# A change to a kernel

A Trainium2 kernel in raw Bass. Each change is traced through the code before it is run; then its result is given, and at the end why.

## The inputs

From the reference program:

~~~python
kernel_name = 'mk_early_fusion_d2_tok_img1024_r4_a2dd02'
~~~

The reference program's inputs, by name, type and shape:

~~~text
x: float32 [16, 3, 96, 96]
txt: float32 [16, 128, 256]
L0_tok_g1: float32 [768]
L0_tok_b1: float32 [768]
L0_tok_W_mlp: float32 [768, 256]
L0_tok_b_mlp: float32 [256]
L0_tok_g2: float32 [256]
L0_tok_b2: float32 [256]
L0_attn_w_qkv: float32 [256, 768]
L0_attn_w_proj: float32 [256, 256]
L0_attn_q_gamma: float32 [16]
L0_attn_q_beta: float32 [16]
L0_attn_k_gamma: float32 [16]
L0_attn_k_beta: float32 [16]
L0_ffn_w_gate: int32 [768, 256]
L0_ffn_w_up: int32 [768, 256]
L0_ffn_w_down: int32 [256, 768]
L1_attn_Wq: float32 [256, 256]
L1_attn_Wk: float32 [256, 256]
L1_attn_Wv: float32 [256, 256]
L1_attn_Wo: float32 [256, 256]
L1_attn_bo: float32 [256]
L1_attn_ln_gamma: float32 [256]
L1_attn_ln_beta: float32 [256]
L1_ffn_w1: float32 [1024, 256]
L1_ffn_b1: float32 [1024]
L1_ffn_w2: float32 [256, 1024]
L1_ffn_b2: float32 [256]
~~~

## The kernel

This version passes the check below. Parts that the changes do not touch are left out, as marked.

~~~python
from contextlib import ExitStack
import concourse.bass as bass
from concourse import mybir
ALU = mybir.AluOpType
ACT = mybir.ActivationFunctionType
F32 = mybir.dt.float32
F16 = mybir.dt.float16
I32 = mybir.dt.int32
AX = mybir.AxisListType
P = 128
EPS = 1e-5
EPS_TOK = -1e-5
WS = 64.0
def fused_block(nc, x, txt, tok_g1, tok_b1, tok_w, tok_bias, tok_g2, tok_b2, w_qkv, w_proj, q_gamma, q_beta,
# ... lines 15 to 17 left out
    _, ST, D = txt.shape
# ... lines 19 to 21 left out
    NI = GH * GW
    S = NI + ST
    N = B * S
    T = 2 * S
    NT = N // T
    SH = S // 2
    DH = q_gamma.shape[0]
    H = D // DH
    HC = P // DH
    JJ = HC // 2
# ... lines 32 to 36 left out
    K0 = F0 // P
    F1 = w1.shape[0]
    K1 = F1 // P
    NS = 2 * H
    UPS = 2 * 2 * 6
    PR = 4
    assert D == 256 and KD == 2 and DH == 16 and SH <= P and T <= 512 and N % T == 0 and NT % 2 == 0
    with ExitStack() as ctx:
        def sb(name, shape, dt=F32, scope=ctx):
            return scope.enter_context(nc.sbuf_tensor(name, shape, dt))
        def ps(name, shape, dt=F32, scope=ctx):
            return scope.enter_context(nc.psum_tensor(name, shape, dt))
# ... lines 49 to 56 left out
        three_halves = sb("three_halves", [P, SH])
        vec1 = sb("vec1", [P, 4, KD])
        b1_sb = sb("b1_sb", [P, K1])
        spread_in = sb("spread_in", [P, 4, SH])
# ... lines 61 to 67 left out
        lnw |= {k: sb("ln_" + k, [P, 2 * SH]) for k in ("ve", "rstd", "t")}
        lnw["wide"] = sb("ln_wide", [P, 2, 4, SH])
        wqkv = [sb(f"wqkv{i}", [P, KD, 3 * D], F16) for i in range(2)]
        wpro = [sb(f"wpro{i}", [P, KD, D], F16) for i in range(2)]
        PAD = P - SH
        qs_flat = [[sb(f"qs{i}{h}", [P, H // 2 * T + PAD], F16) for h in range(2)] for i in range(2)]
        ks_flat = [sb(f"ks{i}", [P, H // 2 * T + PAD], F16) for i in range(2)]
        qs = [[q[:, 0:H // 2 * T].rearrange("p (n t) -> p n t", t=T) for q in pair] for pair in qs_flat]
        ks = [k[:, 0:H // 2 * T].rearrange("p (n t) -> p n t", t=T) for k in ks_flat]
        vp = [sb(f"vp{i}", [SH, 2, 2, H // 2, 2, 32]) for i in range(2)]
# ... lines 78 to 109 left out
        def widen(e, wide, r):
            return e.tensor_tensor(wide, spread_in[:, :, :], r.unsqueeze(1).to_broadcast([P, 4, SH]), ALU.mult)
        class Norm:
# ... lines 113 to 153 left out
            def pe_var(self, pe, n):
                pe.wait_ge(self.s["ln_sq"], n + 1)
                pe.wait_ge(self.s["ln_xc"], n + 1)
                for c in range(KD):
                    for k in range(4):
                        m = pe.matmul(self.bank[32 * k:32 * k + 32, 0:SH], ones_d[:, 0:32], self.w["sq"][:, c, k * SH:(k + 1) * SH],
                                      start=(c == 0), stop=(c == KD - 1))
                m.then_inc(self.s["ln_var"], 1)
            def dve_ve(self, v, n):
# ... lines 163 to 166 left out
                m = v.tensor_scalar(self.w["ve"][:, 0:SH], self.bank[:, 0:SH], -0.5, -0.5 * EPS, ALU.mult, ALU.add)
                if self.twice:
                    m = v.tensor_scalar(self.w["ve"][:, SH:2 * SH], self.bank[:, 0:SH], -0.5 * (1.0 + EPS), -0.5 * EPS * EPS, ALU.mult, ALU.add)
                m.then_inc(self.s["ln_ve"], 1)
            def dve_guess(self, v, n):
                w = slice(0, 2 * SH if self.twice else SH)
# ... lines 173 to 177 left out
            def steps(self, e, n, part=range(3)):
                w = slice(0, 2 * SH if self.twice else SH)
# ... lines 180 to 182 left out
            def wide(self, e, n, f):
                e.wait_ge(self.s["ln_root"], self.NR * n + self.NR - (2 if self.twice else 1))
                widen(e, self.w["wide"][:, f, :, :], self.w["rstd"][:, f * SH:(f + 1) * SH]).then_inc(self.s["ln_root"], 1)
# ... lines 186 to 221 left out
            def act_affine(self, a, n):
                a.wait_ge(self.s["ln_x2"], n + 1)
                for c in range(KD):
                    m = a.activation(self.w["xn"][:, c, :], self.w["xn"][:, c, :], ACT.Identity, scale=vec1[:, 1, c:c + 1], bias=vec1[:, 2, c:c + 1])
# ... lines 226 to 247 left out
        gain = sb("gain", [P, 2, DH], scope=ph)
# ... lines 249 to 255 left out
        pb = [ps(f"pb{i}", [P, 512], scope=ph) for i in range(8)]
# ... lines 257 to 265 left out
        spread = [sb(f"lns_{k}", [P, NT, SH], scope=ph) for k in ("ve", "rstd")]
# ... lines 267 to 273 left out
        with nc.allow_non_contiguous_dma(reason="small vectors"), nc.Block() as block:
            @block.sync
            def _(sp):
# ... lines 277 to 279 left out
                for i, v in enumerate((q_gamma, k_gamma)):
                    sp.dma_start(gain[:, i, :], v.rearrange("(a d) -> a d", a=1).to_broadcast([P, DH])).then_inc(s["gain"], 16)
# ... lines 282 to 294 left out
                for i, v in enumerate((q_beta, k_beta)):
                    for h in range(HC):
                        sp.dma_start(beta[h * DH:(h + 1) * DH, i:i + 1], v.rearrange("(p a) -> p a", a=1)).then_inc(s["w_in"], 16)
                sp.wait_ge(s["w_in"], 16 * (5 + 2 * HC))
            @block.gpsimd
            def _(p):
# ... lines 301 to 311 left out
                p.memset(head_mean[:, :, :], 1.0 / DH).then_inc(s["cst"], 1)
                p.wait_ge(s["cst"], 11)
                for j in range(4):
                    p.affine_select(out=heads[j], in_=heads[j], compare_op=ALU.is_ge, fill=0.0,
                                    base=32 * DH * j, pattern=[[HC * DH, 4], [1, P]], channel_multiplier=-DH).then_inc(s["cst"], 1)
                p.affine_select(out=head_mean[:, :, :], in_=head_mean[:, :, :], compare_op=ALU.is_ge, fill=0.0,
                                base=0, pattern=[[HC * DH, 4], [-DH, 32]], channel_multiplier=1).then_inc(s["cst"], 1)
                p.wait_ge(s["cst"], 16)
                for j in range(4):
                    p.affine_select(out=heads[j], in_=heads[j], compare_op=ALU.is_ge, fill=0.0,
                                    base=DH - 1 - 32 * DH * j, pattern=[[-HC * DH, 4], [-1, P]], channel_multiplier=DH).then_inc(s["cst"], 1)
                p.affine_select(out=head_mean[:, :, :], in_=head_mean[:, :, :], compare_op=ALU.is_ge, fill=0.0,
                                base=DH - 1, pattern=[[-HC * DH, 4], [DH, 32]], channel_multiplier=-1).then_inc(s["cst"], 1)
# ... lines 325 to 329 left out
                for k in range(4):
                    hb = head_back[:, k, :].rearrange("p (h d) -> p h d", d=DH)
                    p.tensor_tensor(hb, hb, gain[:, k // 2, :].unsqueeze(1).to_broadcast([P, HC, DH]), ALU.mult).then_inc(s["cst"], 1)
                p.wait_ge(s["cst"], 28)
                n = 0
                for par in range(2):
                    for buf, r0, r9 in ((qs[par][0], 32, 64), (qs[par][0], 64, P), (qs[par][1], 0, 64), (qs[par][1], 96, P),
                                        (ks[par], 32, 64)):
# ... lines 338 to 342 left out
                    p.memset(ks[par][96:P, :, :], 1.0).then_inc(s["zero_q"], 1)
                    n += 1
                p.wait_ge(s["zero_q"], n)
                p.memset(vp[1][:, :, :, :, :, :], 1.0).then_inc(s["zero_q"], 1)
# ... lines 347 to 349 left out
                p.affine_select(out=quarter[:, :], in_=quarter[:, :], compare_op=ALU.is_ge, fill=0.0,
                                base=-DH, pattern=[[-32, 4]], channel_multiplier=1).then_inc(s["half"], 1)
# ... lines 352 to 356 left out
            @block.vector
            def _(v):
                for par in range(2):
                    for buf in (*qs_flat[par], ks_flat[par]):
# ... lines 361 to 366 left out
                v.memset(vp[0][:, :, :, :, :, :], 1.0).then_inc(s["zero"], 1)
# ... lines 368 to 393 left out
                w3 = raw_qkv[:, :, 0:2 * D].rearrange("p c (h d) -> p c h d", d=DH)
# ... lines 395 to 398 left out
                v.tensor_scalar(wmean[:, :, :], wmean[:, :, :], 1 / DH, None, ALU.mult).then_inc(s["wm"], 1)
                v.wait_ge(s["wm"], 2)
                for c in range(KD):
                    m = v.tensor_tensor(w3[:, c], w3[:, c], wmean[:, c, :].unsqueeze(2).to_broadcast([P, 2 * H, DH]), ALU.subtract)
# ... lines 403 to 456 left out
            @block.scalar
            def _(a):
# ... lines 459 to 462 left out
                a.activation(wqkv[0][:, :, 2 * D:], raw_qkv[:, :, 2 * D:], ACT.Copy, scale=WS).then_inc(s["wcp"], 1)
                a.activation(wpro[0][:, :, :], raw_proj[:, :, :], ACT.Copy, scale=WS).then_inc(s["wcp"], 1)
                for b in range(B):
                    a.wait_ge(s["ttr"], b + 1)
                    a.activation(hT[:, :, b * S + NI:(b + 1) * S],
                                 pb[6 + b % 2][:, 0:KD * ST].rearrange("p (c t) -> p c t", c=KD), ACT.Copy).then_inc(s["h_txt"], 1)
                a.wait_ge(s["wc"], 1)
                a.activation(wqkv[0][:, :, 0:2 * D], raw_qkv[:, :, 0:2 * D], ACT.Copy, scale=WS).then_inc(s["wcp"], 1)
# ... lines 471 to 482 left out
            @block.tensor
            def _(pe):
# ... lines 485 to 527 left out
                pe.wait_ge(s["h_img"], 2)
                for q in range(NT):
                    lns[q].pe_mean(pe, q)
                    if q:
                        lns[q - 1].pe_var(pe, q - 1)
                lns[NT - 1].pe_var(pe, NT - 1)
                pe.wait_ge(s["bcast"], 1)
                for q in range(NT):
# ... lines 536 to 542 stand in the diff
        qkh = sb("qkh", [P, 4, T], F16)
        qkl = sb("qkl", [P, 4, T], F16)
        pr = sb("pr", [SH, PR, JJ, T])
        far = sb("far", [P, 2, 2, S])
        nd = sb("nd", [P, 2, 2, S])
        rden = sb("rden", [P, 2, S])
        rown = sb("rown", [P, 2, S])
        on = sb("on", [P, KD, T])
# ... lines 551 to 553 left out
        qve = sb("qve", [P, SH])
        qnt = sb("qnt", [P, SH])
        qrs = sb("qrs", [P, SH])
        qwide = sb("qwide", [P, 4, SH])
        mx = sb("mx", [SH, 2, 2, H])
        ml = sb("ml", [SH, 2, 2, 2, H], F16)
        mt = sb("mt", [2 * H, 2, S], F16)
# ... lines 561 to 566 left out
        piece = lambda at, n, dt=F32: r1[:, at * T:(at + n) * T].bitcast(dt).rearrange("p (n t) -> p n t", t=T)
        g_hid, g_act, g_hh, g_hl = piece(0, 3), piece(3, 2), piece(5, 3, F16), piece(8, 3, F16)
        p_hid, p_hf, p_upd, p_hh, p_hl = piece(0, 2), piece(2, 2), piece(4, 2), piece(6, 2, F16), piece(8, 2, F16)
        p_ot = r1[0:SH, 10 * T:10 * T + 4 * D].rearrange("p (q d) -> p q d", d=D)
# ... lines 571 to 578 left out
        class Attention:
            def __init__(self, layer, earlier=None, before=None):
                self.layer = layer
                self.first = layer == 0
                self.earlier = earlier
                self.before = before
                self.NP = 3 if self.first else 4
                self.KR = 64 + self.NP * DH
# ... lines 587 to 595 stand in the diff
                self.s = semaphores("qk", "qc", "qhi", "qlo", "qout", "kout", "stk", "v", "vp", "sc", "ex", "av",
                                    "far", "nd", "rd", "rown", "on", "ohi", "olo", "pj", "h", *own)
                self.ln = Norm(bank[0], False, before=before)
            def qk_bank(self, a, k):
                return int(k != 1) if not self.first and a < 2 else k % 2
            def v_bank(self, b, bb):
                return 1 if not self.first and b == 0 else 1 - bb
            def settled(self, e):
                o = self.earlier.s
# ... lines 605 to 610 stand in the diff
                    pe.wait_ge(s["prep"], 4)
                    pe.wait_ge(self.before.s["ln_hi"], a + 1)
                    pe.wait_ge(self.before.s["ln_lo"], a + 1)
                claim(pe, b, s["qc"], 4 * a + k + 1)
                n = 0
                for wi, xi in ((0, xh), (1, xh), (0, xl)):
                    for c in range(KD):
                        m = pe.matmul(bank[b][:, 0:T], wqkv[wi][:, c, k * P:(k + 1) * P], xi[:, c, tile_cols(a)], start=(n == 0), stop=(n == 5))
                        n += 1
                m.then_inc(s["qk"], 1)
            def qvar(self, pe, a):
# ... lines 622 to 624 left out
                for k in range(4):
                    for j in range(4):
                        m = pe.matmul(bank[1][32 * j:32 * j + 32, 0:SH], head_mean[:, k, :], qsq[:, k, j * SH:(j + 1) * SH],
# ... lines 628 to 638 left out
            def maxima(self, pe, b, u):
                s, par = self.s, b % 2
                bb, qt, hh, p0, n = self.unit(u)
# ... lines 642 to 645 left out
                for x in range(n):
                    q0 = (p0 + x) * T + bb * S + qt * SH
                    m = pe.matmul(self.maxb[u % 2][:, x * S:(x + 1) * S], qs_flat[par][hh][0:self.KR, q0:q0 + P],
                                  ks[par][0:self.KR, p0 + x, bb * S:(bb + 1) * S], start=True, stop=True)
                m.then_inc(s["mm"], 1)
            def turn_maxima(self, pe, b, bb):
# ... lines 652 to 654 left out
                for qt in range(2):
                    m = pe.transpose(bank[1].bitcast(F16)[0:2 * H, qt * SH:(qt + 1) * SH],
                                     ml[:, bb, qt, :, :].rearrange("p a b -> p (a b)"), ident16[0:SH, 0:SH])
                m.then_inc(s["mt"], 1)
            def values(self, pe, b, bb, kt):
                s, to = self.s, self.v_bank(b, bb)
                if kt == 0:
                    claim(pe, to, s["vp"], 4 * b + 2 * bb + 2)
                n = 0
                for xi, wi in ((xh, 0), (xh, 1), (xl, 0)):
                    for c in range(KD):
                        m = pe.matmul(bank[to][0:SH, kt * D:(kt + 1) * D], xi[:, c, bass.ds(b * T + bb * S + kt * SH, SH)],
                                      wqkv[wi][:, c, 2 * D:3 * D], start=(n == 0), stop=(n == 5))
                        n += 1
                if kt:
                    m.then_inc(s["v"], 1)
            def scores(self, pe, i, g, bank_free=None):
                s, par = self.s, i % 2
                t, jj = g // 4, g % 4
                bb, c, hh = t // 4, t // 2 % 2, t % 2
                if g % H == 0:
                    if self.first:
                        pe.wait_ge(s["mrow"], 64 * (2 * i + bb + 1))
                    elif g == 0:
                        pe.wait_ge(s["stk"], 256 * (i + 1))
                if bank_free:
                    pe.wait_ge(*bank_free)
                if NS * i + g >= self.ER:
# ... lines 683 to 714 stand in the diff
                claim(pe, 1 - k, s["h" if self.first else "up"], 2 * l + k + 1)
                n = 0
                for wi, oi in ((0, oh), (1, oh), (0, ol)):
                    for c in range(KD):
                        m = pe.matmul(bank[1 - k][:, 0:T], wpro[wi][:, c, k * P:(k + 1) * P], oi[:, c, :], start=(n == 0), stop=(n == 5))
                        n += 1
                m.then_inc(s["pj"], 1)
            def norm_mean(self, pe, l):
# ... lines 723 to 740 left out
            def copy_qk(self, act, a, k):
# ... lines 742 to 745 left out
                scale = 1 / WS if self.first else (0.5 * DH ** -0.5 if k < 2 else 1.0)
                act.activation(qc[:, k, :], bank[self.qk_bank(a, k)][:, 0:T], ACT.Copy, scale=scale).then_inc(s["qc"], 1)
# ... lines 748 to 752 left out
                act.wait_ge(s["qa" if self.first else "qc"], 4 * a + k + 1)
                if a:
                    act.wait_ge(s[("qout", "kout")[k // 2]], 32 * a)
                act.activation(qkh[:, k, :], qc[:, k, :], ACT.Copy).then_inc(s["qhi"], 1)
            def exponentials(self, act, i, g):
                s = self.s
                t, jj = g // 4, g % 4
                if self.first:
# ... lines 761 to 767 stand in the diff
            def copy_values(self, act, b, bb):
                s, par = self.s, b % 2
                act.wait_ge(s["v"], 2 * b + bb + 1)
                if bb == 0 and b >= 2:
                    act.wait_ge(s["av"], 8 * (b - 1))
                src = bank[self.v_bank(b, bb)][0:SH, :].rearrange("p (t g h d) -> p (t g) h d", t=2, h=2, d=DH)
                dst = vp[par][:, bb, :, :, :, :].rearrange("p t g h d -> p (t g) h d")
                for hh in range(2):
                    act.activation(dst[:, :, hh, hh * DH:(hh + 1) * DH], src[:, :, hh, :], ACT.Copy,
                                   scale=1 / WS if self.first else 1.0).then_inc(s["vp"], 1)
            def far_halves(self, act, i, n):
                s, c = self.s, n % 2
                act.wait_ge(s["av"], 8 * i + 2 * n + 2)
                if 4 * i + n - 1 > 0:
                    act.wait_ge(s["nd"], 4 * i + n - 1)
                for y in range(2):
                    act.activation(far[:, c, 1 - y, :], self.avb[c][:, y * S:(y + 1) * S], ACT.Copy, scale=half_hi[:, 0:1]).then_inc(s["far"], 1)
            def update1(self, act, l, k):
# ... lines 786 to 789 left out
                act.activation(upd[:, k, :], bank[1 - k][:, 0:T], ACT.Identity, scale=0.1, bias=bo01[:, k:k + 1]).then_inc(s["up"], 1)
            def high_out(self, act, i, n):
# ... lines 792 to 796 left out
                act.activation(oh[:, c, bb * S:(bb + 1) * S], on[:, c, bb * S:(bb + 1) * S], ACT.Copy).then_inc(s["ohi"], 1)
# ... lines 798 to 806 left out
            def q_variance(self, v, a):
# ... lines 808 to 811 left out
                v.tensor_scalar(qve[:, :], bank[1][:, 0:SH], -0.5, -0.5 * EPS, ALU.mult, ALU.add).then_inc(s["qve"], 1)
# ... lines 813 to 825 left out
            def reduce_maxima(self, v, b, u):
                s = self.s
                bb, qt, hh, p0, n = self.unit(u)
                v.wait_ge(s["mm"], UPS * b + u + 1)
                v.tensor_reduce(mx[:, bb, qt, 8 * hh + p0:8 * hh + p0 + n],
                                self.maxb[u % 2][0:SH, 0:n * S].rearrange("p (h k) -> p h k", h=n), AX.X, ALU.max).then_inc(s["mx"], 1)
# ... lines 832 to 840 left out
            def copy_maxima(self, v, b, bb):
                s = self.s
                v.wait_ge(s["mt"], 2 * b + bb + 1)
                if b:
                    v.wait_ge(s["mrow"], 64 * (2 * b + bb - 1))
                v.tensor_copy(mt[:, bb, :], bank[1].bitcast(F16)[0:2 * H, 0:S]).then_inc(s["mtc"], 1)
            def clip(self, v, i, g):
                s = self.s
                t, jj = g // 4, g % 4
# ... lines 850 to 856 stand in the diff
                v.wait_ge(s["far"], 8 * i + 2 * n + 2)
                if 4 * i + n - 1 > 0:
                    v.wait_ge(s["on"], 4 * i + n - 1)
                v.scalar_tensor_tensor(out=nd[:, c, :, :], in0=self.avb[c][:, 0:2 * S].rearrange("p (y q) -> p y q", y=2),
# ... lines 861 to 866 stand in the diff
                if i:
                    v.wait_ge(s["olo"], 4 * i + n - 3)
                v.tensor_tensor(on[:, c, bb * S:(bb + 1) * S], nd[:, c, 0, :], rown[:, c, :], ALU.mult).then_inc(s["on"], 1)
            def update(self, v, l, k):
                s = self.s
                if self.first:
                    v.wait_ge(s["pj"], 2 * l + k + 1)
                    v.scalar_tensor_tensor(out=hT[:, k, tile_cols(l)], in0=bank[1 - k][:, 0:T], scalar=1 / WS, in1=hT[:, k, tile_cols(l)],
# ... lines 875 to 891 left out
            def low_out(self, p, i, n):
# ... lines 893 to 895 left out
                p.tensor_tensor(ol[:, c, bb * S:(bb + 1) * S], on[:, c, bb * S:(bb + 1) * S], oh[:, c, bb * S:(bb + 1) * S],
                                ALU.subtract).then_inc(s["olo"], 1)
            def leave(self, sp, a):
                s, par = self.s, a % 2
                nstk = 16 * 2 * 2 * self.NP
                for x in range(2):
# ... lines 902 to 904 left out
                    for part, src in enumerate((qkh, qkl)):
                        sp.dma_start(self.bounce[par, part, 2 * x:2 * x + 2].rearrange("k p t -> p k t"),
                                     src[:, 2 * x:2 * x + 2, :]).then_inc(s[("qout", "kout")[x]], 16)
            def stack(self, sp, b):
                s, par = self.s, b % 2
                for x in range(2):
                    sp.wait_ge(s[("qout", "kout")[x]], 32 * (b + 1))
                    if b >= 2:
                        sp.wait_ge(s["sc"], NS * (b - 1))
                    for part in range(self.NP):
                        low = ((0, 1, 0, 1), (0, 0, 1, 1))[x][part]
                        for hh in range(2):
                            src = self.bounce[par, low, 2 * x:2 * x + 2].rearrange("c (j h d) t -> h d (c j) t", h=2, d=DH)[hh]
                            dst = ks[par] if x else qs[par][hh]
                            r = 64 * hh + DH * part
                            sp.dma_start(dst[r:r + DH, :, :], src).then_inc(s["stk"], 16)
            def maxima_rows(self, sp, b, bb):
                s, par = self.s, b % 2
                sp.wait_ge(s["mtc"], 2 * b + bb + 1)
                for hh in range(2):
                    for part in range(2):
                        r = self.KR + part
                        sp.dma_start(qs[par][hh][r:r + 1, :, bb * S:(bb + 1) * S],
                                     mt[H * part + 8 * hh:H * part + 8 * hh + 8, bb, :]).then_inc(s["mrow"], 16)
# ... lines 929 to 932 left out
            def pe_step(self, pe, i, g, score_free=None, sum_free=None):
                a, b, l = i + 2, i + 1, i - 1
                has_a, has_b, w = a < NT, b < NT, self.when(i)
                self.scores(pe, i, g, score_free)
                self.weighted_at(pe, i, g, sum_free)
# ... lines 938 to 955 left out
                    self.norm_mean(pe, l)
                if i and g == self.SPREAD:
                    self.norm_var(pe, l)
                if self.first and has_b and g == 21:
                    self.turn_maxima(pe, b, 0)
                if self.first and has_a and 22 <= g < 26:
                    self.qbc(pe, a, g - 22)
            def act_step(self, act, i, g):
# ... lines 964 to 973 stand in the diff
                if i and g == 5 + self.LAG:
                    self.high_out(act, l, 3)
                if has_b and g in (w["VAL"] + 1, w["VAL"] + 3):
                    self.copy_values(act, b, (g - w["VAL"] - 1) // 2)
                if g in (15, 23, 31):
                    self.high_out(act, i, (g - 15) // 8)
                if i and g == self.MEAN + 2:
                    self.ln.act_square(act, l)
# ... lines 982 to 987 left out
            def dve_step(self, v, i, g):
                a, b, l = i + 2, i + 1, i - 1
                has_a, has_b = a < NT, b < NT
                if not self.first:
                    self.clip(v, i, g)
                if self.first and has_b and 8 <= g < 8 + UPS:
                    self.reduce_maxima(v, b, g - 8)
                if self.first and i == 0 and g < 6:
                    self.reduce_maxima(v, 0, 3 * UPS // 4 + g)
                    if g == 5:
# ... lines 998 to 1009 stand in the diff
                    self.ln.dve_center(v, l)
                if i and g == self.SPREAD:
                    self.ln.dve_ve(v, l)
                    self.ln.dve_guess(v, l)
                if self.first and has_a and g == 11:
                    self.q_variance(v, a)
                if self.first and has_b and g == 21:
                    self.copy_maxima(v, b, 0)
# ... lines 1018 to 1054 left out
        class Gated:
            M, UR, DN, HI, HD = K0, 2, 3, 6, 3
            Q = 1 / 127.0
            NB = 3 * KD * K0 // 4
            def __init__(self, att):
                self.att = att
                self.s = semaphores("w_in", "cast", "turn", "wt", "up", "act", "hid", "hh", "hl", "dn", "h")
# ... lines 1062 to 1087 left out
            def up(self, pe, i, m):
# ... lines 1089 to 1092 left out
                if n0 == 1:
                    pe.wait_ge(self.att.s["ex"], NS * NT)
                if n0 >= self.UR:
                    pe.wait_ge(s["hid"], n0 - self.UR + 1)
# ... lines 1097 to 1107 left out
            def down(self, pe, i, m):
                s = self.s
                pe.wait_ge(s["hl"], self.M * i + m + 1)
                for k in range(KD):
                    if m == 0:
                        if i:
                            pe.wait_ge(s["h"], 2 * i + k - 1)
                        else:
                            pe.wait_ge(self.att.s["nd"], 4 * NT - 1 + k)
# ... lines 1117 to 1145 left out
            def silu(self, act, i, m):
                s, n0 = self.s, self.M * i + m
                act.wait_ge(s["up"], n0 + 1)
                if n0 >= 2:
                    act.wait_ge(s["hid"], n0 - 1)
                act.activation(g_act[:, m % 2, :], bank[2 + 2 * (m % self.UR)][:, 0:T], ACT.Silu, scale=self.Q).then_inc(s["act"], 1)
            def high(self, act, i, m):
                s, n0 = self.s, self.M * i + m
                act.wait_ge(s["hid"], n0 + 1)
                if n0 >= self.HI:
                    act.wait_ge(s["dn"], n0 - self.HI + 1)
                act.activation(g_hh[:, m, :], g_hid[:, m % self.HD, :], ACT.Copy).then_inc(s["hh"], 1)
# ... lines 1158 to 1168 left out
            def hidden(self, v, i, m):
# ... lines 1170 to 1173 left out
                v.scalar_tensor_tensor(out=g_hid[:, m % self.HD, :], in0=bank[3 + 2 * (m % self.UR)][:, 0:T], scalar=self.Q,
                                       in1=g_act[:, m % 2, :], op0=ALU.mult, op1=ALU.mult).then_inc(s["hid"], 1)
# ... lines 1176 to 1204 left out
            def low(self, p, i, m):
                s, n0 = self.s, self.M * i + m
                p.wait_ge(s["hh"], n0 + 1)
# ... lines 1208 to 1216 left out
        class Plain:
# ... lines 1218 to 1220 left out
            def __init__(self, gated, att):
                self.gated, self.att = gated, att
                self.s = semaphores("w_in", "alpha", "sign", "turn", "wt", "up", "hid", "hh", "hl", "dn", "h", "upd", "tr", "ot", "out")
            def sp_load(self, sp):
                g = self.gated.s
                for key in ("hid", "hl", "dn"):
                    sp.wait_ge(g[key], K0 * NT)
# ... lines 1228 to 1254 left out
            def act_turn(self, act, b):
                act.wait_ge(self.s["turn"], b + 1)
                if b == 0:
                    act.wait_ge(self.gated.s["dn"], K0 * NT)
                act.activation(wt[:, 4 * b:4 * b + 4, :], bank[1][:, :].rearrange("p (n q) -> p n q", q=P), ACT.Copy).then_inc(self.s["wt"], 1)
            def up(self, pe, i, m):
                s, n0 = self.s, self.M * i + m
                if n0 == 0:
                    pe.wait_ge(s["wt"], self.NB)
                    pe.wait_ge(self.att.s["cl"], NS * NT)
                if n0 >= self.UR:
                    pe.wait_ge(s["hid"], n0 - self.UR + 1)
# ... lines 1267 to 1276 left out
            def down(self, pe, i, m):
                s = self.s
                pe.wait_ge(s["hl"], self.M * i + m + 1)
                for k in range(KD):
                    if m == 0:
                        if i:
                            pe.wait_ge(s["upd"], 2 * i + k - 1)
                        else:
                            pe.wait_ge(self.att.s["nd"], 4 * NT - 1 + k)
# ... lines 1286 to 1289 left out
            def turn_out(self, pe, l):
                s = self.s
                pe.wait_ge(s["h"], 2 * l + 2)
                for q in range(4):
                    if q % 2 == 0:
                        claim(pe, q // 2, s["ot"], 2 * l + q // 2 + 1)
                    for k in range(KD):
                        mm = pe.transpose(bank[q // 2][0:SH, (q % 2) * D + k * P:(q % 2) * D + (k + 1) * P],
                                          p_hf[:, k, q * SH:(q + 1) * SH], ident[:, :])
# ... lines 1299 to 1306 left out
            def gelu(self, act, i, m):
# ... lines 1308 to 1314 left out
                act.activation(p_hid[:, m % 2, :], bank[2 + m % self.UR][:, 0:T], ACT.Gelu, scale=alpha1[:, m:m + 1],
                               bias=b1_sb[:, m:m + 1]).then_inc(s["hid"], 1)
            def copy_out(self, act, l, half):
# ... lines 1318 to 1321 left out
                act.activation(p_ot[:, 2 * half:2 * half + 2, :], bank[half][0:SH, :].rearrange("p (q d) -> p q d", q=2), ACT.Copy).then_inc(s["ot"], 1)
# ... lines 1323 to 1326 left out
            def high(self, v, i, m):
                s, n0 = self.s, self.M * i + m
                v.wait_ge(s["hid"], n0 + 1)
                if n0 >= self.HR:
                    v.wait_ge(s["dn"], n0 - self.HR + 1)
                v.tensor_copy(p_hh[:, m % self.HR, :], p_hid[:, m % 2, :]).then_inc(s["hh"], 1)
# ... lines 1333 to 1347 left out
            def low(self, p, i, m):
                s, n0 = self.s, self.M * i + m
                p.wait_ge(s["hh"], n0 + 1)
# ... lines 1351 to 1353 left out
            def sp_out(self, sp, l):
                s = self.s
                rows = out.rearrange("b s d -> (b s) d")[l * T:(l + 1) * T, :].rearrange("(q p) d -> p q d", p=SH)
                sp.wait_ge(s["ot"], 2 * l + 2)
                sp.dma_start(rows[0:80], p_ot[0:80, :, :]).then_inc(s["out"], 16)
                sp.dma_start(rows[80:SH], p_ot[80:SH, :, :]).then_inc(s["out"], 16)
        Attention.BACK = 11
        att0 = Attention(0)
        ffn0 = Gated(att0)
        att1 = Attention(1, att0, ffn0.ln)
        ffn1 = Plain(ffn0, att1)
        att0.MEAN, att0.SPREAD = 16, 26
        att1.MEAN, att1.SPREAD = 15, 27
        LAST = NT - 1
        with nc.allow_non_contiguous_dma(reason="rows of a head"), nc.Block() as block:
            @block.tensor
            def _(pe):
                for a in range(2):
# ... lines 1372 to 1374 left out
                    if a == 0:
                        for bb in range(2):
                            for kt in range(2):
                                att0.values(pe, 0, bb, kt)
                    for k in range(4):
                        att0.qbc(pe, a, k)
                for u in range(UPS // 2):
                    att0.maxima(pe, 0, u)
                att0.turn_maxima(pe, 0, 0)
                for u in range(UPS // 2, 3 * UPS // 4):
                    att0.maxima(pe, 0, u)
                for i in range(NT):
                    for g in range(NS):
# ... lines 1388 to 1400 stand in the diff
                        if i == 1 and m == 0:
                            att0.norm_mean(pe, LAST)
                        if i == 1 and m == 2:
                            att0.norm_var(pe, LAST)
                        if i == 1 and m == 5:
                            att0.norm_back(pe, LAST)
                        if (i, m) in ((2, 2), (3, 2), (4, 2), (4, 3)):
                            att1.turn_weights(pe, i - 2 + m - 2)
                        if i == 5 and m in (1, 2, 3):
                            for k in ((0,), (1, 2), (3,))[m - 1]:
                                att1.qk(pe, 0, k)
                        if (i, m) in ((5, 4), (6, 1)):
                            for kt in range(2):
                                att1.values(pe, 0, i - 5, kt)
                        if i == 6 and m in (2, 3, 4):
                            for k in ((0, 1), (2,), (3,))[m - 2]:
# ... lines 1417 to 1423 stand in the diff
                            if g < 3:
                                ffn0.down(pe, LAST, 3 + g)
                            if g == 0:
                                ffn0.norm_back2(pe, LAST - 2)
                            if g == 1:
                                ffn0.norm_var(pe, LAST - 1)
                            if g == 5:
                                ffn0.norm_mean(pe, LAST)
                            if g == 8:
                                ffn0.norm_back(pe, LAST - 1)
                            if g == 10:
                                ffn0.norm_back2(pe, LAST - 1)
                            if g == 11:
                                ffn0.norm_var(pe, LAST)
                            if g == 16:
                                ffn0.norm_back(pe, LAST)
                            if g == 18:
# ... lines 1441 to 1453 stand in the diff
                        if i == 1 and m == 1:
                            att1.norm_mean(pe, LAST)
                        if i == 1 and m == 5:
                            att1.norm_var(pe, LAST)
                        if i == 2 and m == 2:
                            att1.norm_back(pe, LAST)
                for m in range(K1 - ffn1.DN, K1):
                    ffn1.down(pe, LAST, m)
                ffn1.turn_out(pe, LAST)
            @block.scalar
            def _(act):
# ... lines 1465 to 1472 left out
                for i in range(NT):
                    for g in range(NS):
# ... lines 1475 to 1477 left out
                for i in range(NT):
                    for m in range(K0):
                        ffn0.act_slot(act, i, m)
                        if (i, m) == (0, 0):
                            att0.far_halves(act, LAST, 3)
# ... lines 1483 to 1504 left out
                for i in range(NT):
# ... lines 1506 to 1508 left out
                    for g in range(NS):
                        att1.act_step(act, i, g)
                        if i == 0:
                            if g == 0:
                                ffn0.high(act, LAST, K0 - 1)
# ... lines 1514 to 1525 left out
                for i in range(NT):
                    for m in range(K1):
                        ffn1.act_slot(act, i, m)
                        if (i, m) == (0, 0):
                            att1.far_halves(act, LAST, 3)
# ... lines 1531 to 1542 left out
            @block.vector
            def _(v):
# ... lines 1545 to 1552 left out
                att0.copy_maxima(v, 0, 0)
                for u in range(UPS // 2, 3 * UPS // 4):
                    att0.reduce_maxima(v, 0, u)
                for i in range(NT):
                    for g in range(NS):
                        att0.dve_step(v, i, g)
                for i in range(NT):
                    for m in range(K0):
# ... lines 1561 to 1566 stand in the diff
                        if (i, m) == (1, 0):
                            att0.ln.dve_center(v, LAST)
                        if (i, m) == (1, 2):
                            att0.ln.dve_ve(v, LAST)
                            att0.ln.dve_guess(v, LAST)
                        if i == 1 and m in (3, 4, 5):
                            att0.ln.steps(v, LAST, range(m - 3, m - 2))
                        if (i, m) == (2, 0):
# ... lines 1575 to 1579 left out
                for i in range(NT):
                    for g in range(NS):
# ... lines 1582 to 1605 left out
                            if g == 16:
                                ffn0.ln.dve_scale(v, LAST)
                            if g == 18:
                                ffn0.ln.dve_scale2(v, LAST)
                        if i in (1, 2) and g == 4:
                            ffn1.dve_scales(v, i - 1)
                for i in range(NT):
                    for m in range(K1):
# ... lines 1614 to 1619 stand in the diff
                        if (i, m) == (1, 0):
                            att1.update(v, LAST, 1)
                        if (i, m) == (1, 1):
                            att1.ln.dve_center(v, LAST)
                        if (i, m) == (1, 5):
                            att1.ln.dve_ve(v, LAST)
                            att1.ln.dve_guess(v, LAST)
                        if (i, m) in ((1, 6), (1, 7), (2, 0)):
# ... lines 1628 to 1631 left out
            @block.gpsimd
            def _(p):
# ... lines 1634 to 1641 left out
                for i in range(NT):
                    for m in range(K0):
# ... lines 1644 to 1651 left out
                        if i == 2 and m in (1, 3):
                            p.wait_ge(ffn0.s["hl"], K0 * i + m + 1)
# ... lines 1654 to 1681 left out
            @block.sync
# ... lines 1683 to 1729 left out
~~~

## The check

Each version is built for the chip and then run in the instruction-level simulator with its race detector on. The run must end, and the outputs must be finite and agree with the reference within bounds. A version can fail by a data race, a semaphore race, a deadlock, NaN or inf, wrong values, a read of memory that it has not written, or a refusal by the build. The simulator fills memory that was never written with NaN and refuses most reads of bytes that still belong to an earlier tile. The race detector takes semaphore waits and drains, with what follows from them, as order. Queue order serves between TensorE's matmuls and transposes, except in the row-tile case below; on another engine it does not order a compute instruction's write after an earlier compute instruction's read, whatever the distance. It also counts as data races, when nothing orders them, two engines on one PSUM bank and 32-partition quadrant, reads included; two matmuls from different row tiles of one tiling mode into one bank and quadrant; and two Pool instructions in which different Q7 cores both read or both write the same 16 partitions, the cores being counted from each operand's start partition. A wait on an engine's compute instruction covers its earlier compute instructions. Most reads of SBUF or PSUM bytes last written under another tensor's name are refused, padding included.

## Change 1, to the kernel above

~~~diff
--- before.py
+++ after.py
@@ -536,7 +536,8 @@
                     lns[q].pe_bcast(pe, q, ROOT_DVE + q)
         ph.close()
         end_phase()
-        bank = [ps(f"bank{i}", [P, 512]) for i in range(8)]
+        banks = ps("banks", [P, 8 * 512])
+        bank = [banks[:, 512 * i:512 * (i + 1)] for i in range(8)]
         wt = sb("wt", [P, 3 * KD * K0, P], F16)
         xc2 = sb("ln_xc2", [P, KD, T])
         qc = sb("qc", [P, 4, T])
@@ -587,9 +588,9 @@
                 self.KX = self.KR + 2 if self.first else self.KR
                 self.LAG = 2 if self.first else 3
                 self.maxb = bank[2:4]
-                self.expb = bank[4:6] if self.first else bank[2:6]
+                self.exp0 = 4 if self.first else 2
                 self.avb = bank[6:8]
-                self.ER = len(self.expb)
+                self.ER = 3 if self.first else 6
                 self.bounce = nc.dram_tensor(f"bounce{layer}", (2, 2, 4, P, T), F16).ap()
                 own = (("qsq", "qvar", "qve", "qroot", "qbc", "qn", "qa", "mm", "mx", "ml", "mt", "mtc", "mrow") if self.first
                        else ("w_in", "cl", "up", "bo", "prep", "zero", "wt", "wcp"))
@@ -605,6 +606,12 @@
                 for key, value in (("qlo", 4 * NT), ("qout", 32 * NT), ("kout", 32 * NT), ("sc", NS * NT), ("av", 8 * NT),
                                    ("nd", 4 * NT), ("on", 4 * NT), ("qk", 4 * NT), ("v", 2 * NT), ("olo", 4 * NT), ("pj", 2 * NT), ("h", 2 * NT)):
                     e.wait_ge(o[key], value)
+            def block(self, i, g, kt):
+                n = 2 * ((NS * i + g) % self.ER) + kt
+                return (self.exp0 + n // 3) * 512 + n % 3 * S
+            def block_pair(self, i, g):
+                at, step = self.block(i, g, 0), self.block(i, g, 1) - self.block(i, g, 0)
+                return banks[0:SH, at:at + 2 * step].rearrange("p (y q) -> p y q", y=2)[:, :, 0:S]
             def qk(self, pe, a, k):
                 s, b = self.s, self.qk_bank(a, k)
                 if k == 0 and not self.first:
@@ -683,32 +690,32 @@
                     pe.wait_ge(s["ex" if self.first else "cl"], NS * i + g - self.ER + 1)
                 for kt in range(2):
                     k0 = (c * JJ + jj) * T + bb * S + kt * SH
-                    m = pe.matmul(self.expb[g % self.ER][:, kt * S:(kt + 1) * S], ks_flat[par][0:self.KX, k0:k0 + P],
+                    at = self.block(i, g, kt)
+                    m = pe.matmul(banks[:, at:at + S], ks_flat[par][0:self.KX, k0:k0 + P],
                                   qs[par][hh][0:self.KX, c * JJ + jj, bb * S:(bb + 1) * S], start=True, stop=True)
                 m.then_inc(s["sc"], 1)
-            def weighted(self, pe, i, t, kt, bank_free=None):
+            def weighted(self, pe, i, t, bank_free=None):
                 s, par = self.s, i % 2
                 bb, c, hh = t // 4, t // 2 % 2, t % 2
-                if kt == 0:
-                    pe.wait_ge(s["ex"], NS * i + 4 * t + 4 if self.first else 8 * i + t + 1)
-                    if t % 4 == 0:
-                        pe.wait_ge(s["vp"], 4 * i + 2 * bb + 2)
-                    if bank_free:
-                        pe.wait_ge(*bank_free)
-                    if hh == 0 and 4 * i + 2 * bb + c - 1 > 0:
-                        pe.wait_ge(s["nd"], 4 * i + 2 * bb + c - 1)
-                for jj in range(JJ):
-                    m = pe.matmul(self.avb[c][32 * jj:32 * jj + 32, hh * S:(hh + 1) * S], vp[par][:, bb, kt, c * JJ + jj, hh, :],
-                                  pr[:, t % PR, jj, kt * S:(kt + 1) * S], start=(hh == 0 and kt == 0), stop=(kt == 1),
-                                  skip_group_check=True)
-                if kt == 1:
-                    m.then_inc(s["av"], 1)
+                pe.wait_ge(s["ex"], NS * i + 4 * t + 4 if self.first else 8 * i + t + 1)
+                if t % 4 == 0:
+                    pe.wait_ge(s["vp"], 4 * i + 2 * bb + 2)
+                if bank_free:
+                    pe.wait_ge(*bank_free)
+                if hh == 0 and 4 * i + 2 * bb + c - 1 > 0:
+                    pe.wait_ge(s["nd"], 4 * i + 2 * bb + c - 1)
+                for kt in range(2):
+                    for jj in range(JJ):
+                        m = pe.matmul(self.avb[c][32 * jj:32 * jj + 32, hh * S:(hh + 1) * S], vp[par][:, bb, kt, c * JJ + jj, hh, :],
+                                      pr[:, t % PR, jj, kt * S:(kt + 1) * S], start=(hh == 0 and kt == 0), stop=(kt == 1),
+                                      skip_group_check=True)
+                m.then_inc(s["av"], 1)
             def weighted_at(self, pe, i, g, bank_free=None):
                 t, q = divmod(g - 4 - self.LAG, 4)
                 if t < 0:
                     i, t = i - 1, 8 + t
-                if i >= 0 and q % 2 == 0:
-                    self.weighted(pe, i, t, q // 2, bank_free)
+                if i >= 0 and q == 0:
+                    self.weighted(pe, i, t, bank_free)
             def project(self, pe, l, k):
                 s = self.s
                 pe.wait_ge(s["olo"], 4 * l + 4)
@@ -761,7 +768,7 @@
                     act.wait_ge(s["sc"], NS * i + g + 1)
                     if jj == 0 and 8 * i + t - PR + 1 > 0:
                         act.wait_ge(s["av"], 8 * i + t - PR + 1)
-                    act.activation(pr[:, t % PR, jj, :], self.expb[g % self.ER][0:SH, 0:T], ACT.Exp, scale=DH ** -0.5).then_inc(s["ex"], 1)
+                    act.activation(pr[:, t % PR, jj, :].rearrange("p (y q) -> p y q", y=2), self.block_pair(i, g), ACT.Exp, scale=DH ** -0.5).then_inc(s["ex"], 1)
                 elif jj == 3:
                     act.wait_ge(s["cl"], NS * i + g + 1)
                     act.activation(pr[:, t % PR, :, :], pr[:, t % PR, :, :], ACT.Exp).then_inc(s["ex"], 1)
@@ -850,7 +857,7 @@
                 v.wait_ge(s["sc"], NS * i + g + 1)
                 if jj == 0 and 8 * i + t - PR + 1 > 0:
                     v.wait_ge(s["av"], 8 * i + t - PR + 1)
-                v.tensor_scalar(pr[:, t % PR, jj, :], self.expb[g % self.ER][0:SH, 0:T], -10.0, 10.0, ALU.max, ALU.min).then_inc(s["cl"], 1)
+                v.tensor_scalar(pr[:, t % PR, jj, :].rearrange("p (y q) -> p y q", y=2), self.block_pair(i, g), -10.0, 10.0, ALU.max, ALU.min).then_inc(s["cl"], 1)
             def normalise(self, v, i, n):
                 s = self.s
                 bb, c = n // 2, n % 2
@@ -861,6 +868,9 @@
                                        scalar=half_lo[:, 0:1], in1=far[:, c, :, :], op0=ALU.mult, op1=ALU.add).then_inc(s["nd"], 1)
                 v.wait_ge(s["nd"], 4 * i + n + 1)
                 v.reciprocal(rden[:, c, :], nd[:, c, 1, :]).then_inc(s["rd"], 1)
+            def divide(self, v, i, n):
+                s = self.s
+                bb, c = n // 2, n % 2
                 v.wait_ge(s["rd"], 4 * i + n + 1)
                 v.stream_shuffle(rown[:, c, :], rden[:, c, :], [(x + DH) % 32 for x in range(32)]).then_inc(s["rown"], 1)
                 v.wait_ge(s["rown"], 4 * i + n + 1)
@@ -964,10 +974,10 @@
                 a, b, l = i + 2, i + 1, i - 1
                 has_a, has_b, w = a < NT, b < NT, self.when(i)
                 self.exponentials(act, i, g)
-                if i and g == 3 + self.LAG:
+                if i and g == 1 + self.LAG:
                     self.far_halves(act, l, 3)
-                if g in (11 + self.LAG, 19 + self.LAG, 27 + self.LAG):
-                    self.far_halves(act, i, (g - 11 - self.LAG) // 8)
+                if g in (9 + self.LAG, 17 + self.LAG, 25 + self.LAG):
+                    self.far_halves(act, i, (g - 9 - self.LAG) // 8)
                 if has_a and g == w["QK"]:
                     for k in range(4):
                         self.copy_qk(act, a, k)
@@ -998,12 +1008,16 @@
                         self.split_maxima(v, 0, 1)
                 if self.first and g == 6:
                     self.copy_maxima(v, i, 1)
-                if i and g == 4 + self.LAG:
+                if i and g == 2 + self.LAG:
                     self.normalise(v, l, 3)
+                if i and g == 3 + self.LAG:
+                    self.divide(v, l, 3)
                 if i and g in (13, 14):
                     self.update(v, l, g - 13)
-                if g in (12 + self.LAG, 20 + self.LAG, 28 + self.LAG):
-                    self.normalise(v, i, (g - 12 - self.LAG) // 8)
+                if g in (10 + self.LAG, 18 + self.LAG, 26 + self.LAG):
+                    self.normalise(v, i, (g - 10 - self.LAG) // 8)
+                if g in (11 + self.LAG, 19 + self.LAG, 27 + self.LAG):
+                    self.divide(v, i, (g - 11 - self.LAG) // 8)
                 if self.first and has_b and g == 19:
                     self.split_maxima(v, b, 0)
                 if i and g == self.MEAN + 1:
@@ -1388,13 +1402,11 @@
                         att0.pe_step(pe, i, g)
                         if 1 <= i <= 5 and g in (17, 29) and (i, g) != (5, 29):
                             ffn0.pe_turn(pe, 2 * (i - 1) + g // 29)
-                att0.weighted_at(pe, LAST, NS)
                 for i in range(NT):
                     for m in range(K0):
                         ffn0.pe_slot(pe, i, m)
                         if i == 0 and m == 0:
                             att0.weighted_at(pe, LAST, NS + 2)
-                            att0.weighted_at(pe, LAST, NS + 4)
                             att0.norm_back(pe, LAST - 1)
                         if i == 0 and m in (3, 4):
                             att0.project(pe, LAST, m - 3)
@@ -1417,7 +1429,7 @@
                                 att1.qk(pe, 1, k)
                 for i in range(NT):
                     for g in range(NS):
-                        score_free = (ffn0.s["hid"], K0 * NT - 1 + g // 2) if i == 0 and g < 4 else None
+                        score_free = (ffn0.s["hid"], K0 * NT - 1 + g // 3) if i == 0 and g < 6 else None
                         sum_free = (ffn0.s["h"], 2 * NT) if i == 0 and g == 7 else None
                         att1.pe_step(pe, i, g, score_free, sum_free)
                         if i == 0:
@@ -1441,13 +1453,11 @@
                                 ffn0.norm_back2(pe, LAST)
                         if 3 <= i <= 6 and g in (18, 24):
                             ffn1.pe_turn(pe, 2 * (i - 3) + g // 24)
-                att1.weighted_at(pe, LAST, NS + 1)
                 for i in range(NT):
                     for m in range(K1):
                         ffn1.pe_slot(pe, i, m)
                         if i == 0 and m == 0:
                             att1.weighted_at(pe, LAST, NS + 3)
-                            att1.weighted_at(pe, LAST, NS + 5)
                             att1.norm_back(pe, LAST - 1)
                         if i == 0 and m in (5, 6):
                             att1.project(pe, LAST, m - 5)
@@ -1561,6 +1571,7 @@
                         ffn0.dve_slot(v, i, m)
                         if (i, m) == (0, 0):
                             att0.normalise(v, LAST, 3)
+                            att0.divide(v, LAST, 3)
                             att0.ln.dve_scale(v, LAST - 1)
                         if i == 0 and m in (4, 5):
                             att0.update(v, LAST, m - 4)
@@ -1614,6 +1625,7 @@
                         ffn1.dve_slot(v, i, m)
                         if (i, m) == (0, 0):
                             att1.normalise(v, LAST, 3)
+                            att1.divide(v, LAST, 3)
                             att1.ln.dve_scale(v, LAST - 1)
                         if (i, m) == (0, 7):
                             att1.update(v, LAST, 0)
~~~

### Trace

1. Hunks in order.
 - `bank`: eight PSUM tensors become one `banks` [P, 4096] fp32, with `bank[i]` an AP slice of 512 columns.
 - Attention init: `expb` is replaced by `exp0` = 4 (layer 0) or 2 (layer 1); `ER` goes 2 to 3 and 4 to 6.
 - `block`, `block_pair`: score slots of two S-wide blocks, three blocks per bank.
 - `scores`: writes `banks[:, at:at+S]`. `weighted`: both kt at once, `av` once per t.
 - `exponentials`, `clip`: read `block_pair`, write `pr` as (y q).
 - `normalise` split, the rest becoming `divide` (`rown`, `on`, semaphores `rd`, `rown`, `on`).
 - `act_step`/`dve_step`: far_halves and normalise two slots earlier, divide one slot after normalise.
 - Tails: NS, NS+4 (layer 0) and NS+1, NS+5 (layer 1) calls removed; `divide` added twice.
 - `score_free`: `g // 3`, g < 6.

2. Sizes. `maxima` writes `x * S` blocks for up to n heads; UPS = 24 units over 2 bb × 2 qt × 2 hh gives 3 units per 8 heads, so n reaches 3 and 3S ≤ 512. `rows[80:SH]` gives SH > 80, so S lies in 162..170. Three blocks end at column 510 at most. The new tensor is 8 × 2 KiB = 16 KiB per partition, the whole PSUM, exactly as the eight tensors were.

3. Do operations on `bank[i]` still work on an AP? `bank[1].bitcast(F16)[0:2 * H, ...]` is a bitcast of a column slice, the form that `r1[:, ...].bitcast(dt)` in `piece` already uses. Slicing and rearranging work on APs too. Bank 1 starts at fp32 column 512, fp16 column 1024, aligned. Closed by `piece`.

4. Does `block_pair` address the right bytes? Layer 0, slot 0: n = 0, 1, columns 2048 and 2048+S, step S. Slot 1: n = 2 at 2048+2S, n = 3 at 2560, step 512-2S; the slice has 2(512-2S) columns, split into two rows of 512-2S ≥ S, cut to S. Slot 2: n = 4, 5 at 2560+S and 2560+2S. In bounds. Layer 1, slot 5: n = 10, 11, bank 5 blocks 1 and 2, ending at bank offset 3S ≤ 510. Each matmul stays in one bank. The activation reading two banks with slot 1 is legal; the Trainium skill ("Advanced Engine Details and Errata") allows one instruction to read several PSUM banks. The `pr` output splits T = 2S as (2, S). Values are right.

5. `start=True` clears written-bits of a whole bank. Does slot 1's first matmul harm slot 0's result in bank 4? Each score block is one matmul with start and stop, so nothing later accumulates on it, and only bits, not data, are cleared. Closed.

6. Who orders the new slots by bank? Layer 0, i = 0.
 - idx 0: PE writes bank 4 columns 0..2S, `m.then_inc(s["sc"], 1)`, sc = 1.
 - ACT: `act.wait_ge(s["sc"], NS * i + g + 1)` with value 1, then reads `banks[0:SH, ...]` bank 4, partitions 0..SH-1.
 - idx 1: PE tests `if NS * i + g >= self.ER`, 1 >= 3, false: no wait. It writes n = 2, which is `(4 + 2 // 3) * 512 + 2 * S`, bank 4, all 128 partitions.
 So ACT's read of slot 0 and PE's write of slot 1 are in the same bank and in the same quadrants. Is there another wait in between? `g % H == 0` is false for g = 1, and `bank_free` is None in `att0.pe_step(pe, i, g)`. `weighted_at(0, 0)` gives t = -2, i = -1, skipped. Some lines of `pe_step` are left out, so one hidden wait there at g = 0 cannot be excluded from this trip alone; later trips are needed.

7. Middle trips, layer 0. PE at idx x ≥ 3 waits `ex` >= x - 2, so only exp x-3 is known complete.
 - idx 3: slot 0, bank 4. The wait is ex >= 1, exp 0 done. ACT may be in exp 1, whose slot is blocks n = 2, 3, banks 4 and 5. Conflict on bank 4.
 - idx 4: slot 1, n = 2 bank 4 and n = 3 bank 5. The wait is ex >= 2; exp 2 reads n = 4, 5 in bank 5. Conflict on bank 5.
 - idx 5: slot 2, bank 5. The wait is ex >= 3; exp 3 reads bank 4, no conflict, but exp 4, once sc = 5, reads n = 3 in bank 5. Conflict again.
 `weighted` waits `ex` >= 4t + 4 only at g = 4t + 6, after scores(g), so before scores(4t+7) exps up to index 4t+3 are done; exps 4t+4 to 4t+6 stay free. With t = 0, idx 7 (slot 1) is written into banks 4 and 5 while exp 6 (slot 0, bank 4) is only bounded by sc = 7. No wait closes this. For the hidden lines to close it they would need to wait for the newest exponential at nearly every g, which would defeat the ring.

8. Was the old ring safe in this respect? Old idx x used `expb[g % 2]` and waited ex >= x - 1: the previous exp on that same bank was complete, and exp x-1 read the other bank. One slot per bank was what made the count enough. The new wait protects bytes only. The Trainium skill ("PSUM — Partial Sum Buffer") says to guard by bank and quadrant, not by address, and that disjoint columns of one bank still collide.

9. Layer 1 likewise: slots 0 and 1 share bank 2. PE idx 1 waits `score_free` hid >= K0*NT - 1 and nothing on `cl` (1 < 6), while DVE `clip` of idx 0 reads bank 2. Same conflict against VectorE for idx 1 and `clip` 0.

10. `score_free`: g 0..2 use n = 0..5, banks 2 and 3; g 3..5 use banks 4 and 5. Gated's last m = K0-1 is in the higher pair if K0 is even, and values K0*NT-1 and K0*NT match g // 3 = 0, 1. Closed.

11. Weighted timing: att0 t = 7 needs g = 34 = NS+2; att1 g = 35 = NS+3; both remain. `av` for t = 2n+1 is issued at g = 8n+8+LAG, and far_halves at 8n+9+LAG waits 8i+2n+2. PE runs weighted only on exps from earlier slots (4t+3 < 4t+4+LAG). No cycle is seen.

12. `divide`: it waits rd and rown before each use; normalise n waits on >= 4i+n-1, so the `nd[:, c]`, `rden[:, c]` and `rown[:, c]` of n-2 are consumed first. PE's reuse of avb[c] waits `nd`, which still comes after the PSUM read. Closed.

13. Weighing. Addresses, values, slot order and the split all hold. The packed score ring puts two slots into one bank while the waits count only slots, so TensorE writes and ScalarE reads share bank 4 or 5 unordered from layer 0's first scores onward. The race detector counts that on every schedule lacking such order, and it is met before anything in layer 1. The forecast is a data race by PSUM bank conflict.

Verdict before the run: it fails with a data race (chance of passing: 4 in 100).

### Result

The version failed with a data race.

~~~text
PsumBankConflict: PSUM bank conflict (core 0): Activation READ(banks) and the earlier PE WRITE(banks) both use PSUM bank 4, partitions 0-31, and nothing orders them: the earlier instruction is PE instruction #390 and engine Activation is only synchronized with PE instructions through #381.
Prior Instruction I-1062 :  PE Matmult out=[dt.float32@banks_set+2212:[[4096, 128], [1, 164]]] in=[dt.float16@qs00_set+984:[[2670, 114], [1, 164]], dt.float16@ks0_set+1066:[[2670, 114], [1, 128]]] start_tensor_calc=True stop_tensor_calc=True tile_size=(128, 128) tile_position=(0, 0)  update:S[p2_sc]++1
Current Instruction I-7919 : ACT Activation wait:S[p2_sc]>=2 out=[dt.float32@pr_set+328:[[5248, 82], [1, 328]]] in=[dt.float32@banks_set+2376:[[4096, 82], [184, 2], [1, 164]], 0, 0.25, 0] func=ActivationFunctionType.Exp  update:S[p2_ex]++1
~~~

## Why change 1 failed

Another version passed the same check. Against the failing version (the hunks that bear on the fault; 2 others are left out):

~~~diff
--- before.py
+++ after.py
@@ -588,9 +587,9 @@
                 self.KX = self.KR + 2 if self.first else self.KR
                 self.LAG = 2 if self.first else 3
                 self.maxb = bank[2:4]
-                self.exp0 = 4 if self.first else 2
+                self.expb = bank[4:6] if self.first else bank[2:6]
                 self.avb = bank[6:8]
-                self.ER = 3 if self.first else 6
+                self.ER = len(self.expb)
                 self.bounce = nc.dram_tensor(f"bounce{layer}", (2, 2, 4, P, T), F16).ap()
                 own = (("qsq", "qvar", "qve", "qroot", "qbc", "qn", "qa", "mm", "mx", "ml", "mt", "mtc", "mrow") if self.first
                        else ("w_in", "cl", "up", "bo", "prep", "zero", "wt", "wcp"))
@@ -606,12 +605,6 @@
                 for key, value in (("qlo", 4 * NT), ("qout", 32 * NT), ("kout", 32 * NT), ("sc", NS * NT), ("av", 8 * NT),
                                    ("nd", 4 * NT), ("on", 4 * NT), ("qk", 4 * NT), ("v", 2 * NT), ("olo", 4 * NT), ("pj", 2 * NT), ("h", 2 * NT)):
                     e.wait_ge(o[key], value)
-            def block(self, i, g, kt):
-                n = 2 * ((NS * i + g) % self.ER) + kt
-                return (self.exp0 + n // 3) * 512 + n % 3 * S
-            def block_pair(self, i, g):
-                at, step = self.block(i, g, 0), self.block(i, g, 1) - self.block(i, g, 0)
-                return banks[0:SH, at:at + 2 * step].rearrange("p (y q) -> p y q", y=2)[:, :, 0:S]
             def qk(self, pe, a, k):
                 s, b = self.s, self.qk_bank(a, k)
                 if k == 0 and not self.first:
@@ -690,8 +683,7 @@
                     pe.wait_ge(s["ex" if self.first else "cl"], NS * i + g - self.ER + 1)
                 for kt in range(2):
                     k0 = (c * JJ + jj) * T + bb * S + kt * SH
-                    at = self.block(i, g, kt)
-                    m = pe.matmul(banks[:, at:at + S], ks_flat[par][0:self.KX, k0:k0 + P],
+                    m = pe.matmul(self.expb[g % self.ER][:, kt * S:(kt + 1) * S], ks_flat[par][0:self.KX, k0:k0 + P],
                                   qs[par][hh][0:self.KX, c * JJ + jj, bb * S:(bb + 1) * S], start=True, stop=True)
                 m.then_inc(s["sc"], 1)
             def weighted(self, pe, i, t, bank_free=None):
@@ -768,7 +760,7 @@
                     act.wait_ge(s["sc"], NS * i + g + 1)
                     if jj == 0 and 8 * i + t - PR + 1 > 0:
                         act.wait_ge(s["av"], 8 * i + t - PR + 1)
-                    act.activation(pr[:, t % PR, jj, :].rearrange("p (y q) -> p y q", y=2), self.block_pair(i, g), ACT.Exp, scale=DH ** -0.5).then_inc(s["ex"], 1)
+                    act.activation(pr[:, t % PR, jj, :], self.expb[g % self.ER][0:SH, 0:T], ACT.Exp, scale=DH ** -0.5).then_inc(s["ex"], 1)
                 elif jj == 3:
                     act.wait_ge(s["cl"], NS * i + g + 1)
                     act.activation(pr[:, t % PR, :, :], pr[:, t % PR, :, :], ACT.Exp).then_inc(s["ex"], 1)
@@ -857,7 +849,7 @@
                 v.wait_ge(s["sc"], NS * i + g + 1)
                 if jj == 0 and 8 * i + t - PR + 1 > 0:
                     v.wait_ge(s["av"], 8 * i + t - PR + 1)
-                v.tensor_scalar(pr[:, t % PR, jj, :].rearrange("p (y q) -> p y q", y=2), self.block_pair(i, g), -10.0, 10.0, ALU.max, ALU.min).then_inc(s["cl"], 1)
+                v.tensor_scalar(pr[:, t % PR, jj, :], self.expb[g % self.ER][0:SH, 0:T], -10.0, 10.0, ALU.max, ALU.min).then_inc(s["cl"], 1)
             def normalise(self, v, i, n):
                 s = self.s
                 bb, c = n // 2, n % 2
~~~

The packed ring puts three S-wide blocks in a bank, two blocks per slot. With S = 164, slot 0 is columns 2048 and 2212 (bank 4); slot 1 is 2376 (bank 4) and 2560 (bank 5), the 184 step in the message.

The named Matmult writes 2212. Its operand offsets, qs00 984 = 3·328 and ks0 1066 = 984 + 82, make it g = 3, kt = 1. Its wait, `NS * i + g - self.ER + 1`, is ex >= 1, so only exponential 0 is known done. The named Activation waits sc >= 2 and reads 2376: exponential 1. Its wait reaches only scores 0 and 1, so neither instruction orders the other, and both use bank 4, partitions 0-31. The bytes differ; the count protects slots, while the rule, in the message and in the Trainium skill ("PSUM — Partial Sum Buffer"), goes by bank and quadrant.

The repair restores `self.expb[g % self.ER]` with `self.ER = len(self.expb)`. One slot per bank makes ex >= x - 1 cover the last reader of that bank: a cure. The same skill page reports an error and mostly wrong read data when such accesses overlap, so a chip is exposed too (not run).

The trace in hindsight. The forecast was right. Step 7's first case decided it: "idx 3: slot 0, bank 4. The wait is ex >= 1" against exp 1 is the exact pair reported.

Step 7 is false at "exps 4t+4 to 4t+6 stay free": `scores` at 4t+7 itself waits ex >= 4t+5, so exp 4t+4 is done and only 4t+5 and 4t+6 are free. Its idx 7 against exp 6 example still holds.

The result settles that no left-out line orders the idx 3 pair. Step 6's pair, idx 1 against exp 0, rested on left-out `pe_step` lines and is not the pair reported. Step 9's layer 1 conflict was not run; the passing version lacks it, with one slot per bank there too.

To carry over. When a PSUM ring is repacked so that slots share or straddle banks, recount its reuse wait per bank and quadrant: each write needs every other-engine reader of that bank to be ordered, not only the reader of the same slot.
